# A change to a kernel

A Trainium2 kernel in Tile. Each change is traced through the code before it is run; then its result is given, and at the end why.

## The inputs

The reference program's inputs, by name, type and shape:

~~~text
x: float32 [8, 2048, 64]
adj: int32 [2048, 2048]
L0_gnn_W: float32 [64, 64]
L0_gnn_a: float32 [128, 1]
L0_gnn_node_weights: float32 [2048]
L0_gnn_node_bias: float32 [2048]
L0_gnn_ln_gamma: float32 [64]
L0_gnn_ln_beta: float32 [64]
L1_gnn_w0: float32 [1, 1]
L1_gnn_b0: float32 [1]
L1_gnn_wa: float32 [64]
L1_gnn_ba: float32 [64]
L2_gnn_W_self: float32 [64, 64]
L2_gnn_b_self: float32 [64]
L2_gnn_W_neigh: float32 [64, 64]
L2_gnn_b_neigh: float32 [64]
L2_gnn_ln_gamma: float32 [64]
L2_gnn_ln_beta: float32 [64]
L3_gnn_Wh: float32 [4, 64, 64]
L3_gnn_bh: float32 [4, 64]
L3_gnn_Wo: float32 [64, 256]
L3_gnn_bo: float32 [64]
L3_gnn_gamma: float32 [64]
L3_gnn_beta: float32 [64]
~~~

## The kernel

This version passes the check below. Parts that the changes do not touch are left out, as marked.

~~~python
from contextlib import ExitStack
import concourse.bass as bass
import concourse.tile as tile
from concourse import mybir
from concourse.masks import make_identity
from concourse._compat import with_exitstack
F32 = mybir.dt.float32
BF16 = mybir.dt.bfloat16
F16 = mybir.dt.float16
FP8 = mybir.dt.float8e4
I32 = mybir.dt.int32
U32 = mybir.dt.uint32
# ... lines 13 to 15 left out
PSUM = bass.MemoryType.PSUM
P = 128
# ... lines 18 to 24 left out
def kernel_body(ctx: ExitStack, tc: tile.TileContext, ins: dict, out: bass.AP):
    nc = tc.nc
    x, adj = ins["x"], ins["adj"]
    B, N, D = x.shape
    NT = N // P
    BD = B * D
    NP = B // 2
    CW = 512
    NCH = N // CW
    TPC = CW // P
    HN = ins["L3_gnn_Wh"].shape[0]
    GN = 64
    GB = 32
    NG = P // GN
    GS = 5
# ... lines 40 to 48 left out
    QS = [(s, x[0]) for s in range(GS) for x in blocks_of(s)]
# ... lines 50 to 54 left out
    const = ctx.enter_context(tc.tile_pool(name="const", bufs=1))
    ident = const.tile([P, P], F32, name="ident")
# ... lines 57 to 79 left out
    def transposed(dst, src, psp):
        pt = psp.tile([P, NP, P], F32, name="pt")
# ... lines 82 to 85 left out
    main = fast.enter_context(tc.tile_pool(name="main", bufs=1))
# ... lines 87 to 124 left out
    X = main.tile([P, NT, B, D], F32, name="X")
# ... lines 126 to 133 left out
    src = main.tile([P, NT, GS, NG], U32, name="src")
# ... lines 135 to 139 left out
    DENSE = 8
# ... lines 141 to 154 left out
    wp = l0.enter_context(tc.tile_pool(name="l0w", bufs=1, reuse_waits="tile"))
# ... lines 156 to 158 left out
    aw = adj_.enter_context(tc.tile_pool(name="adjw", bufs=1, reuse_waits="tile"))
    ap_ = adj_.enter_context(tc.tile_pool(name="adjp", bufs=2, reuse_waits="tile"))
    aps = adj_.enter_context(tc.tile_pool(name="adjps", bufs=2, space=PSUM, reuse_waits="tile"))
    def load(it):
        at = ap_.tile([P, N], I32, name="at", bufs=3)
# ... lines 164 to 207 left out
    def node_products(t0, wk, ps):
# ... lines 209 to 211 left out
        for q in range(HALF):
# ... lines 213 to 217 left out
            ph = ps.tile([P, NP, P], F32, name="ph", bufs=3)
# ... lines 219 to 233 left out
        for q, ph in enumerate(held):
# ... lines 235 to 251 left out
    nc.vector.tensor_copy(ident_h, ident)
    before = aw.tile([P, P], F32, name="before")
    nc.gpsimd.iota(before, pattern=[[1, P]], base=0, channel_multiplier=-1, allow_small_or_imprecise_dtypes=True)
# ... lines 255 to 270 left out
    for c, ends_of in enumerate(([b for _, b in WINDOWS[:-1]], [a for a, _ in WINDOWS[1:]])):
# ... lines 272 to 276 left out
    for it in range(NT):
        at = ats.pop(it) if it in ats else load(it)
        nc.scalar.dma_start(X[:, it], x[:, it * P:(it + 1) * P, :].rearrange("b p d -> p b d"))
        on = ap_.tile([P, N], BF16, name="on")
        nc.scalar.activation(on, at, AF.Sign, bias=minus_half, accum_out=deg[:, it:it + 1])
# ... lines 282 to 284 left out
        for c in range(NCH if it < DENSE else 0):
            pt = aps.tile([P, TPC, P], F32, name="pt")
            for k in range(TPC):
                j0 = (c * TPC + k) * P
                nc.tensor.matmul(pt[:, k], on[:, j0:j0 + P], ident_bf, start=True, stop=True)
            nc.scalar.activation(ET[:, c * TPC:(c + 1) * TPC, it * P:(it + 1) * P], pt, AF.Relu, saturate=False)
# ... lines 291 to 315 left out
        nc.scalar.activation(apart, node_half, AF.Abs, scale=2.0, bias=ends[:, it:it + 1])
        nc.vector.tensor_scalar(SelT[:, it], apart, deg[:, it:it + 1], None, op0=ALU.is_lt, saturate=False)
        pl = plist[:, 1:1 + GS * NG * (SL + 1)].rearrange("p (g l) -> p g l", l=SL + 1)
        ps = plist[:, CW // 2:CW // 2 + GE].rearrange("p (s n) -> p s n", n=P)
        for s in range(GS):
# ... lines 321 to 323 left out
        for k in range(GN // GB):
            of = [q for q, x in enumerate(QS) if x[1] == k]
            nc.scalar.activation(Sel[:, it, :, of[0]:of[-1] + 1].rearrange("p g q n -> p q g n"),
                                 ps.rearrange("p s (g k n) -> p s g k n", k=GN // GB, n=GB)[:, FIRST_OF[k]:LAST_OF[k] + 1, :, k],
                                 AF.Copy, saturate=False)
        at_ = ap_.tile([P, GS, NG], F32, name="at_")
        nc.vector.tensor_tensor(at_, place.unsqueeze(2).to_broadcast(at_.shape),
                                pl[:, :, SL].rearrange("p (s g) -> p s g", g=NG), ALU.subtract)
        hit = ap_.tile([P, GS * NG, SL], F32, name="hit")
# ... lines 333 to 337 left out
        nc.vector.tensor_scalar(src[:, it], at_, -1.0, float(N), op0=ALU.mult, op1=ALU.add)
# ... lines 339 to 341 left out
    wk = l0.enter_context(tc.tile_pool(name="l0k", bufs=2, reuse_waits="tile"))
    ps_e = l0.enter_context(tc.tile_pool(name="l0pse", bufs=2, space=PSUM, reuse_waits="tile"))
    ps_o = l0.enter_context(tc.tile_pool(name="l0pso", bufs=3, space=PSUM, reuse_waits="tile"))
    ps_w = l0.enter_context(tc.tile_pool(name="l0psw", bufs=1, space=PSUM, reuse_waits="tile"))
    held, zs, stats = {}, {}, {}
    def fetch(it):
        hs = wk.tile([P, GS * NG, B, D], F32, name="hs")
        for s in range(GS):
            for g in range(NG):
                gather(hs[:, s * NG + g].rearrange("p b d -> p (b d)"), htab0, it, s, g)
        selTf = wk.tile([P, GE], F32, name="selTf")
        nc.scalar.activation(selTf, SelT[:, it], AF.Copy)
        self_ = wk.tile([P, NG, NQ, GB], F32, name="self_")
        nc.scalar.activation(self_, Sel[:, it], AF.Copy)
        s1g = wk.tile([P, NG, B], F32, name="s1g")
        nc.vector.tensor_tensor(s1g, S1[:, it].unsqueeze(1).to_broadcast(s1g.shape),
                                group.unsqueeze(2).to_broadcast(s1g.shape), ALU.mult)
        pe = ps_e.tile([P, GS, NG * B], F32, name="pe")
        for s in range(GS):
            nc.tensor.matmul(pe[:, s], selTf[:, s * P:(s + 1) * P], s1g.rearrange("p g b -> p (g b)"), start=True, stop=True)
        held[it] = hs, self_, pe
    def weights(it):
        hs, self_, pe = held[it]
        wm = wk.tile([P, GS * NG, B], F32, name="wm")
        nc.vector.tensor_tensor(wm, pe.rearrange("p s (g b) -> p (s g) b", b=B), hs[:, :, :, 0], ALU.add)
        w = ps_w.tile([P, GS * NG, B], F32, name="w")
# ... lines 368 to 371 left out
    def weigh(it):
# ... lines 373 to 375 left out
        for n, ss in enumerate(TOGETHER):
            for s in ss:
                own = slice(s * NG, (s + 1) * NG)
# ... lines 379 to 389 left out
    def divide(it):
# ... lines 391 to 394 left out
        for b in range(B):
            nc.scalar.activation(z[:, b], z[:, b], AF.Copy, scale=rd[:, b:b + 1])
# ... lines 397 to 411 left out
    def normalise(it):
        rstd, nmr = stats.pop(it)
        own = slice(it % 2 * B, it % 2 * B + B)
        normed([X[:, it]], (rstd[:, own], nmr[:, own]))
    engines = {mybir.EngineType.PE, mybir.EngineType.Activation, mybir.EngineType.DVE, mybir.EngineType.Pool}
    with tc.manual_schedule(engines=engines):
        fetch(0)
        for k in range(NT + 3):
            if k + 1 < NT:
                fetch(k + 1)
            if k < NT:
                weights(k)
            if 1 <= k <= NT:
                divide(k - 1)
# ... lines 426 to 438 left out
    with ExitStack() as l1:
        wp = l1.enter_context(tc.tile_pool(name="l1w", bufs=1, reuse_waits="tile"))
        wk = l1.enter_context(tc.tile_pool(name="l1k", bufs=2, reuse_waits="tile"))
        pa = l1.enter_context(tc.tile_pool(name="l1pa", bufs=8, space=PSUM, reuse_waits="tile"))
# ... lines 443 to 456 left out
        R = wp.tile([P, NT, 3, 2, 2, HB * D], BF16, name="R")
        AT_ONCE = 4
        def make_rows(t0, pw):
            fs = []
            for t in range(t0, t0 + AT_ONCE):
                f = pw.tile([P, B, D], F32, name="f", bufs=AT_ONCE + 1)
                nc.scalar.activation(f, X[:, t], AF.Exp, scale=w0, bias=bb)
                fs.append(f)
            for f in fs:
                nc.scalar.activation(f, f, AF.Ln, bias=ones_col)
            for t, f in zip(range(t0, t0 + AT_ONCE), fs):
# ... lines 468 to 474 left out
                pieces = [R[:, t, q].rearrange("p h a n -> p (h a n)") for q in range(3)]
                nc.gpsimd.tensor_copy(pieces[0], rf)
                rest = pw.tile([P, 2 * BD], F32, name="rest")
                nc.vector.tensor_tensor(rest, rf, pieces[0], ALU.subtract)
                nc.scalar.copy(pieces[1], rest)
                nc.gpsimd.tensor_tensor(pieces[2], rest, pieces[1], ALU.subtract)
# ... lines 481 to 499 left out
        FIRST = 3
        sums = {}
        with tc.tile_pool(name="l1r", bufs=2, reuse_waits="tile") as pw:
# ... lines 503 to 509 left out
        for it in range(FIRST):
            finish(it, sums[it])
        gk = l1.enter_context(tc.tile_pool(name="l1g", bufs=8, reuse_waits="tile"))
        quads = [(it, c) for it in range(NT - 1, DENSE - 1, -1) for c in range(len(TOGETHER))]
        rss, selfs = {}, {}
        def fetch(n):
            if n < len(quads):
                it, c = quads[n]
                rss[n] = {}
                for s in TOGETHER[c]:
                    for g in range(NG):
                        rss[n][s, g] = gk.tile([P, 2, BD], F32, name="rs")
                        gather(rss[n][s, g].rearrange("p h n -> p (h n)"), rtab, it, s, g)
# ... lines 523 to 536 left out
        fetch(0)
        fetch(1)
        steps = [(it, jt) for it in range(FIRST, DENSE) for jt in range(NT)]
        LATE, EARLY = 10, 4
        n = 0
        for k, (it, jt) in enumerate(steps):
# ... lines 543 to 547 left out
            while n < len(quads) and n * (len(steps) - LATE - EARLY) <= (k - LATE) * len(quads):
                add_edges(n)
                fetch(n + 2)
                n += 1
    xtab = dram.tile([N + 1, BD], F32, name="xtab")
    ytab = dram.tile([N + 1, BD], F32, name="ytab")
    no_row(xtab)
    no_row(ytab)
    f3w = fast.enter_context(tc.tile_pool(name="f3w", bufs=1, reuse_waits="tile"))
    recs = f3w.tile([P, NT, B], F32, name="recs")
    last_recs = f3w.tile([P, HN, B], F32, name="last_recs")
    RD = 2 * HN * NP
    recT = f3w.tile([RD, P], F32, name="recT")
    few = f3w.tile([RD, NT], F32, name="few")
    early = ExitStack()
    hp = early.enter_context(tc.tile_pool(name="f3h", bufs=1, reuse_waits="tile"))
# ... lines 564 to 569 stand in the diff
    xTs = {}
    mean_row = f3w.tile([P, P], F32, name="mean_row")
    nc.vector.memset(mean_row, 1.0 / (B * P))
    shift = f3w.tile([P, 1], F32, name="shift")
    keep = f3w.tile([P, 2], F32, name="keep")
    nc.vector.memset(keep[:, 0:1], 1.0)
    nc.vector.memset(keep[:, 1:2], 0.0)
    for k in range(2):
# ... lines 578 to 583 stand in the diff
        xTs[it] = hp.tile([P, NP * P], F32, name="xT", bufs=2)
        nc.scalar.activation(xTs[it], px.rearrange("p a n -> p (a n)"), AF.Identity, scale=keep[:, 0:1], bias=keep[:, 1:2])
    G = hp.tile([P, HN, P], F32, name="G")
    AT = hp.tile([P, HN, P], F32, name="AT")
    WoT = hp.tile([P, HN, P], F32, name="WoT")
    blocks = {}
    def load_weights(h):
        wb = hp.tile([P, P], F32, name=f"wb{h}")
        nc.gpsimd.memset(wb, 0.0)
        ob = hp.tile([P, P], F32, name=f"ob{h}")
        nc.gpsimd.memset(ob, 0.0)
        for k in range(2):
            half = slice(k * D, (k + 1) * D)
            nc.sync.dma_start(wb[half, half], ins["L3_gnn_Wh"][h])
            nc.sync.dma_start(ob[half, half], ins["L3_gnn_Wo"][:, h * D:(h + 1) * D])
        blocks[h] = wb, ob
    def prepare(h):
        wb, ob = blocks[h]
        for k in range(2):
            half = slice(k * D, (k + 1) * D)
            nc.vector.tensor_scalar(wb[half, half], wb[half, half], wb[half, k * D:k * D + 1], None, op0=ALU.subtract)
        pg = misc([P, P])
        nc.tensor.matmul(pg, wb, wb, start=True, stop=True)
        nc.vector.tensor_copy(G[:, h], pg)
        pw = misc([P, 2, P])
        nc.tensor.transpose(pw[:, 0], wb, ident)
        nc.tensor.transpose(pw[:, 1], ob, ident)
# ... lines 611 to 614 left out
    self_sc = hp.tile([P, HN], F32, name="self_sc")
    def own_scores(h):
        pu = misc([P, NP * P])
        nc.tensor.matmul(pu, G[:, h], xTs[0], start=True, stop=True)
        nc.vector.scalar_tensor_tensor(pu, pu, 1.0, xTs[0], op0=ALU.mult, op1=ALU.mult, accum_out=self_sc[:, h:h + 1])
    def set_shifts():
        pm = misc([P, HN])
        nc.tensor.matmul(pm, mean_row, self_sc, start=True, stop=True)
        nc.vector.tensor_scalar(self_sc, pm, -1.0, LEVEL, op0=ALU.mult, op1=ALU.add)
        for h in range(HN):
            for k in range(2):
                row = slice(k * D, k * D + 1)
                nc.vector.tensor_copy(G[row, h, row], self_sc[row, h:h + 1])
    with ExitStack() as l2:
        wp = l2.enter_context(tc.tile_pool(name="l2w", bufs=1, reuse_waits="tile"))
        wk = l2.enter_context(tc.tile_pool(name="l2k", bufs=2, reuse_waits="tile"))
        ps_m = l2.enter_context(tc.tile_pool(name="l2pm", bufs=2, space=PSUM, reuse_waits="tile"))
        Wsn = wp.tile([P, 2, P], F32, name="Wsn")
        nc.gpsimd.memset(Wsn, 0.0)
        for k, w in enumerate(("L2_gnn_W_self", "L2_gnn_W_neigh")):
# ... lines 635 to 651 left out
        with ExitStack() as turned:
            tk = turned.enter_context(tc.tile_pool(name="l2t", bufs=2, reuse_waits="tile"))
            ps = turned.enter_context(tc.tile_pool(name="l2ps", bufs=2, space=PSUM, reuse_waits="tile"))
            pa = turned.enter_context(tc.tile_pool(name="l2py", bufs=2, space=PSUM, reuse_waits="tile"))
            for t in turns:
                xT = tk.tile([P, NP, P], F32, name="xT")
                transposed(xT, X[:, t], ps)
                py = pa.tile([P, NP, 2, P], F32, name="py")
                for p in range(NP):
                    nc.tensor.matmul(py[:, p].rearrange("p a n -> p (a n)"), xT[:, p],
# ... lines 662 to 664 left out
                nc.scalar.copy(y, py[:, :, 1])
# ... lines 666 to 671 left out
                nc.scalar.copy(mid, rest)
                nc.gpsimd.tensor_tensor(lo, rest, mid, ALU.subtract)
                nc.vector.tensor_tensor(X[:, t], X[:, t], over(b2, [P, B, D]), ALU.add)
        gk = l2.enter_context(tc.tile_pool(name="l2g", bufs=8, reuse_waits="tile"))
        pa = l2.enter_context(tc.tile_pool(name="l2pa", bufs=4, space=PSUM, reuse_waits="tile"))
        pz = l2.enter_context(tc.tile_pool(name="l2pz", bufs=2, space=PSUM, reuse_waits="tile"))
        sums, rss, selfs, shown = {}, {}, {}, []
# ... lines 679 to 689 left out
        def scaled(to, v, stats, k, b):
            rstd, nmr = stats
            own = slice(k * B + b, k * B + b + 1)
            nc.scalar.activation(to[:, b], v[:, b], AF.Identity, scale=rstd[:, own], bias=nmr[:, own])
        def both(v, stats, k, b, on_dve):
            rstd, nmr = stats
            for i, b_ in enumerate((b, b + 1, b + B // 2, b + B // 2 + 1)):
                own = slice(k * B + b_, k * B + b_ + 1)
# ... lines 698 to 704 left out
        def chain(ts, st, left):
# ... lines 706 to 709 left out
            for k, t in enumerate(ts):
# ... lines 711 to 732 left out
            for k, t in enumerate(ts):
# ... lines 734 to 775 left out
        def fetch(n):
            if n < len(quads):
                it, c = quads[n]
                rss[n] = {}
                for s in TOGETHER[c]:
                    for g in range(NG):
                        rss[n][s, g] = gk.tile([P, BD], F32, name="rs")
                        gather(rss[n][s, g], ytab, it, s, g)
# ... lines 784 to 794 left out
        beside = {**{2 + 4 * h: (prepare, h) for h in range(HN)}, 64: (turn_nodes, 0),
                  **{72 + 8 * h: (own_scores, h) for h in range(HN)}, 104: (set_shifts,)}
        steps = [(it, jt) for it in range(DENSE) for jt in range(NT)]
        LATE, EARLY = 18, 10
        engines = {mybir.EngineType.PE, mybir.EngineType.Activation, mybir.EngineType.DVE, mybir.EngineType.Pool}
        with tc.manual_schedule(engines=engines):
            fetch(0)
            fetch(1)
# ... lines 803 to 805 left out
            for k, (it, jt) in enumerate(steps):
# ... lines 807 to 813 left out
                if k in beside:
                    f, *a = beside[k]
# ... lines 816 to 818 left out
                while n < len(quads) and n * (len(steps) - LATE - EARLY) <= (k - LATE) * len(quads):
                    add_edges(n)
                    fetch(n + 2)
                    n += 1
            while chains:
                advance()
    ptab = dram.tile([N, 3 * BD], BF16, name="ptab")
    ktab = dram.tile([N + 1, BE], F32, name="ktab")
    no_row(ktab)
    utab = dram.tile([NT, P, BD], F32, name="utab")
    dtab = dram.tile([NT, RD, P], F32, name="dtab")
    itab = dram.tile([NT, RD, P], F32, name="itab")
    bo = rows("bo", ins["L3_gnn_bo"], f3w)
# ... lines 832 to 842 stand in the diff
                nc.gpsimd.memset(hb[:, :, end:end + 1], 1.0)
        Us, os, xss, xsTs, ws, pos, h2s, zs, dTs, Rs, hTs = ({} for _ in range(11))
        def quarters(W, v, hs):
            pq = ps_s.tile([P, 2, 2, 2, P], F32, name="pscore")
            for n, h in enumerate(hs):
                for k in range(2):
                    own = slice(k * D, (k + 1) * D)
                    for j in range(2):
                        to = own if j == 0 else slice((1 - k) * D, (2 - k) * D)
                        nc.tensor.matmul(pq[to, j, n].rearrange("p a n -> p (a n)"), W[own, h, own],
                                         v(h)[own, 2 * j:2 * j + 2].rearrange("p a n -> p (a n)"), start=True, stop=True)
            return pq
        def sides(it, h0):
            pu = quarters(G, lambda h: xTs[it].rearrange("p (a n) -> p a n", n=P), (h0, h0 + 1))
            if h0 == 0:
                Us[it] = wk.tile([P, NP, HN, P], F32, name="U")
            U = Us[it].rearrange("p (j a) h n -> p j a h n", j=2)
            nc.scalar.copy(U[:, :, :, h0], pu[:, :, 0])
            nc.vector.tensor_copy(U[:, :, :, h0 + 1], pu[:, :, 1])
        TURN = (0, 2, 1, 4, 3)
        steps = [(it, g, s) for it in range(NT) for g in range(NG) for s in TURN]
        OPEN, CLOSE = (0, 2), (1, 3)
        def fetch(k):
# ... lines 866 to 877 stand in the diff
            pscore = ps_s.tile([P, 2, CW], F32, name="pscore")
            xsT = xsTs.pop(k)
            for p in range(NP):
                for k_ in range(2):
                    half = slice(k_ * D, (k_ + 1) * D)
                    f0 = p * HN * ni
                    nc.tensor.matmul(pscore[:, k_, f0:f0 + HN * ni].rearrange("p (h i) -> p h i", i=ni),
                                     xsT[half, p], Us[it][half, p, :, i0:i0 + ni], start=True, stop=True)
            w = ws[k] = wk.tile([P, 2, NP, HN, ni], F32, name="w", bufs=4)
            nc.scalar.activation(w.rearrange("p k a h i -> p k (a h i)"), pscore[:, :, 0:NP * HN * ni], AF.Exp)
            edge = Sel[:, it, g].rearrange("p q n -> p (q n)")[:, FROM[s]:FROM[s] + ni].unsqueeze(1).to_broadcast([P, NP * 2 * HN, ni])
            wt = w.rearrange("p k a h i -> p (k a h) i")
            nc.vector.scalar_tensor_tensor(wt, wt, 3.0e38, edge, op0=ALU.min, op1=ALU.mult)
        def back(k):
            it, g, s = steps[k]
            xs, w = xss.pop(k), ws.pop(k)
            for blk, a, b in blocks_of(s):
                if s == OPEN[blk]:
                    pos[it, g, blk] = ps_o.tile([P, NP, HN, GB], F32, name="po")
                po = pos[it, g, blk]
                for p in range(NP):
                    for k_ in range(2):
                        half = slice(k_ * D, (k_ + 1) * D)
                        f0 = p * P + k_ * D
                        nc.tensor.matmul(po[half, p, :, a - blk * GB:b - blk * GB], xs[:, f0:f0 + D],
                                         w[:, k_, p, :, a - WINDOWS[s][0]:b - WINDOWS[s][0]],
                                         start=(s == OPEN[blk] and p == 0), stop=(s == CLOSE[blk] and p == NP - 1))
            for blk, a, b in blocks_of(s):
                if s == CLOSE[blk]:
                    if (g, blk) == (0, 0):
                        os[it] = wk.tile([P, HN, NP, P], F32, name="o", bufs=1)
                    nc.vector.tensor_copy(os[it][:, :, :, node_block(g, blk)].rearrange("p h a i -> p a h i"), pos.pop((it, g, blk)))
            if (g, s) == (NG - 1, TURN[-1]) and it < NT - 1:
                rows_of = dtab[it].rearrange("(k n) i -> k (n i)", k=2)
                for k_ in range(2):
                    nc.sync.dma_start(rows_of[k_:k_ + 1], os[it][k_ * D:k_ * D + 1].rearrange("p h a i -> p (h a i)"))
                dTs[it] = wk.tile([2 * HN * NP, P], F32, name="dT")
                nc.sync.dma_start(dTs[it], dtab[it])
        def invert(it):
# ... lines 917 to 922 left out
            R = Rs[it] = wk.tile([P, HN, 2, 2, P], F32, name="R", bufs=1)
# ... lines 924 to 928 left out
        def last_invert(it):
            pd = ps_s.tile([P, 2, CW], F32, name="pscore")
            for h in range(HN):
                for p in range(NP):
                    for k in range(2):
                        half = slice(k * D, (k + 1) * D)
                        n = h * NP + p
                        nc.tensor.matmul(pd[:, k, n:n + 1], os[it][half, h, p], keep[half, 1:2], start=True, stop=True)
# ... lines 937 to 941 left out
        def through_w(it, h0):
# ... lines 943 to 945 left out
            nc.scalar.copy(z.rearrange(flat), pn.rearrange(flat))
            nc.vector.scalar_tensor_tensor(z.rearrange(flat), z.rearrange(flat), 0.2, z.rearrange(flat), op0=ALU.mult, op1=ALU.max)
        def divide(it, h0):
            z = zs[it, h0].rearrange("p j h a n -> p j h (a n)")
            nc.vector.tensor_tensor(z, z, Rs[it][:, h0:h0 + 2].rearrange("p h j a n -> p j h (a n)"), ALU.mult)
        def wo_all(it):
            ph = ps_s.tile([P, 2, CW], F32, name="pscore")
            for h in range(HN):
                z = zs[it, h - h % 2]
                for k in range(2):
                    own = slice(k * D, (k + 1) * D)
                    for j in range(2):
                        to = own if j == 0 else slice((1 - k) * D, (2 - k) * D)
                        nc.tensor.matmul(ph[to, j, 0:2 * P], WoT[own, h, own],
                                         z[own, j, h % 2].rearrange("p a n -> p (a n)"), start=(h == 0), stop=(h == HN - 1))
            hTs[it] = wk.tile([P, 2, 2, P], F32, name="hT", bufs=1)
            nc.scalar.copy(hTs[it].rearrange("p j a n -> p j (a n)"), ph[:, :, 0:2 * P])
# ... lines 963 to 973 stand in the diff
            eng.tensor_tensor(hb[:, :, 1:1 + P].rearrange("p a (k d) -> p a k d", d=D), h2s[it].rearrange("p (a k) d -> p a k d", k=2),
                              over(bo, [P, NP, 2, D]), ALU.add)
            nc.sync.dma_start(ktab[it * P:(it + 1) * P, :], hb.rearrange("p a e -> p (a e)"))
# ... lines 977 to 985 stand in the diff
        def add_head(it, h, ph):
            dst = wk.tile([P, B, D], F32, name="h2h" if h else "h2a", bufs=1)
            nc.vector.tensor_tensor(dst, ph.rearrange("p a (k d) -> p (a k) d", k=2), along(last_recs[:, h]), ALU.mult)
            if h == 0:
                h2s[it] = dst
            elif h < HN - 1:
                nc.vector.tensor_tensor(h2s[it], h2s[it], dst, ALU.add)
            else:
                so_far = h2s[it]
                h2 = h2s[it] = wk.tile([P, B, D], F32, name="h2")
                HB = B // 2
                nc.vector.tensor_tensor(h2[:, 0:HB], so_far[:, 0:HB], dst[:, 0:HB], ALU.add)
                for k in range(2):
                    nc.vector.tensor_tensor(h2[:, HB + 1 - k::2], so_far[:, HB + k::2], dst[:, HB + k::2], ALU.add)
# ... lines 1000 to 1010 stand in the diff
            hp3 = wk.tile([P, 3, BD], BF16, name="hp3")
            rest = wk.tile([P, BD], F32, name="rest", bufs=1)
            nc.scalar.copy(hp3[:, 0], h2f)
            nc.vector.tensor_tensor(rest, h2f, hp3[:, 0], ALU.subtract)
            nc.scalar.copy(hp3[:, 1], rest)
            eng.tensor_tensor(hp3[:, 2], rest, hp3[:, 1], ALU.subtract)
            nc.sync.dma_start(ptab[it * P:(it + 1) * P, :], hp3.rearrange("p k n -> p (k n)"))
            eng.tensor_tensor(X[:, it], X[:, it], over(b3, [P, B, D]), ALU.add)
        nodes_of = {}
        U2 = [f3w.tile([P, NP, 2, P], F32, name=f"U2_{k}") for k in range(2)]
        bar = f3w.tile([P, NG, GN // GB, B, GB], BF16, name="bar")
        def make_bar():
# ... lines 1023 to 1025 left out
            nc.vector.tensor_tensor(not_own, ident[:, 0:GN], ident[:, GN:P], ALU.add)
            nc.vector.tensor_scalar(not_own, not_own, -1.0, -NEG, op0=ALU.add, op1=ALU.mult)
            nc.vector.memset(bar, 0.0)
            for g in range(NG):
                own = slice(g * GN, (g + 1) * GN)
                for k in range(GN // GB):
                    nc.vector.tensor_copy(bar[own, g, k], not_own[own, k * GB:(k + 1) * GB].unsqueeze(1).to_broadcast([GN, B, GB]))
        def node_side(it, pool, **kw):
            hi = pool.tile([P, 3, BD], BF16, name="hi")
            nc.sync.dma_start(hi.rearrange("p k n -> p (k n)"), ptab[it * P:(it + 1) * P, :])
            for k in range(2):
                half = slice(k * D, (k + 1) * D)
                nc.sync.dma_start(U2[it % 2][half, :, k], utab[it, half, :].rearrange("p (a n) -> p a n", n=P))
            selTb = pool.tile([P, 2, P], BF16, name="selTb")
            nc.scalar.activation(selTb.rearrange("p s n -> p (s n)"), SelT[:, it, MID * P:(MID + 2) * P], AF.Copy)
            self_ = pool.tile([P, NG, 2, GB], F32, name="self_", **kw)
# ... lines 1042 to 1080 stand in the diff
            through_w(t, 0)
            through_w(t, 2)
            last_invert(t)
            turn_back(t - 1)
# ... lines 1085 to 1091 stand in the diff
    with ExitStack() as fifth:
        fp = fifth.enter_context(tc.tile_pool(name="f5w", bufs=1, reuse_waits="tile"))
        gk = fifth.enter_context(tc.tile_pool(name="f5g", bufs=9, reuse_waits="tile"))
        fk = fifth.enter_context(tc.tile_pool(name="f5k", bufs=2, reuse_waits="tile"))
        ps_t = fifth.enter_context(tc.tile_pool(name="f5pst", bufs=2, space=PSUM, reuse_waits="tile"))
        ps_s = fifth.enter_context(tc.tile_pool(name="f5pss", bufs=2, space=PSUM, reuse_waits="tile"))
        ps_e = fifth.enter_context(tc.tile_pool(name="f5pse", bufs=1, space=PSUM, reuse_waits="tile"))
        ps_o = fifth.enter_context(tc.tile_pool(name="f5pso", bufs=1, space=PSUM, reuse_waits="tile"))
        g3 = rows("g3", ins["L3_gnn_gamma"], fp)
        for it in range(2):
# ... lines 1102 to 1107 left out
        hss, hsTs, pes, ws, wxs, zs, stats, sums = ({} for _ in range(8))
        def fetch(u):
            it, s = units[u]
            hs = hss[u] = gk.tile([P, NG, B, E], F32, name="hs")
            for g in range(NG):
                gather(hs[:, g].rearrange("p b e -> p (b e)"), ktab, it, s, g)
        def pairs(v):
            return v.rearrange("p g (a k) e -> p g a (k e)", k=2)[:, :, :, 1:1 + P]
        def turn(u):
            it, s = units[u]
            hs = hss[u]
            if s in BY_ROWS:
                hi, _, selTb = nodes_of[it]
                pe = pes[u] = ps_e.tile([P, NG, B, D], F32, name="pe")
                for q in range(3):
                    for g in range(NG):
                        nodes = slice(g * GN, (g + 1) * GN)
                        nc.tensor.matmul(pe[:, g].rearrange("p b d -> p (b d)"), selTb[nodes, s - MID],
                                         hi[nodes, q], start=(q == 0), stop=(q == 2))
                return
            hsT = hsTs[u] = fk.tile([P, NG, NP, P], F32, name="hsT", bufs=3)
            for g in range(NG):
                pt = ps_t.tile([P, NP, P], F32, name="pt")
                for p in range(NP):
                    nc.tensor.transpose(pt[:, p], pairs(hs)[:, g, p], ident)
                nc.scalar.copy(hsT[:, g], pt)
        def score(u):
            it, s = units[u]
            if s in BY_ROWS:
                hs = hss[u]
                pr = fk.tile([P, NG, B, D], F32, name="pr", bufs=1)
                sc = fk.tile([P, NG * B], F32, name="sc")
                nc.vector.tensor_tensor(pr.rearrange("p g (a k) d -> p g a (k d)", k=2),
                                        pes.pop(u).rearrange("p g (a k) d -> p g a (k d)", k=2), pairs(hs), ALU.mult)
                nc.vector.tensor_reduce(sc, pr.rearrange("p k b d -> p (k b) d"), AX.X, ALU.add)
                ws[u] = fk.tile([P, NG * B], F32, name="w_mid")
                nc.scalar.activation(ws[u], sc, AF.Exp, bias=shift)
                return
            k = blocks_of(s)[0][0]
            hsT = hsTs.pop(u)
            U = U2[it % 2]
            pscore = ps_s.tile([P, NG, B, GB], F32, name="ps2")
            for g in range(NG):
                nc.tensor.matmul(pscore[:, g].rearrange("p b i -> p (b i)"), SelT[:, it, s * P:(s + 1) * P],
                                 bar[:, g, k].rearrange("p b i -> p (b i)"), start=True, stop=False)
                for p in range(NP):
                    nc.tensor.matmul(pscore[:, g, 2 * p:2 * p + 2], hsT[:, g, p], U[:, p, :, node_block(g, k)],
                                     start=False, stop=(p == NP - 1))
            ws[u] = fk.tile([P, NG, B, GB], F32, name="w2", bufs=3)
            nc.scalar.activation(ws[u].rearrange("p g b i -> p (g b i)"), pscore.rearrange("p g b i -> p (g b i)"), AF.Exp, bias=shift)
# ... lines 1158 to 1171 left out
        def back(u):
            it, s = units[u]
            if s == ORDER[0]:
                sums[it] = ps_o.tile([P, 2, CW], F32, name="po")
            po = sums[it][:, :, 0:B // 2 * E].rearrange("p j (b e) -> p j b e", e=E)
            hs, w = hss.pop(u), ws.pop(u)
            if s == MID:
                self_, wx = nodes_of[it][1], wxs.pop(u)
                for k in range(GN // GB):
                    first, last = s == BEGIN[k], s == END[k]
                    for j in range(2):
                        for g in range(NG):
                            nc.tensor.matmul(po[node_block(g, k), j].rearrange("p b e -> p (b e)"), self_[:, g, k],
                                             wx[:, g, j * B // 2:(j + 1) * B // 2].rearrange("p b e -> p (b e)"), start=first, stop=last)
                return
            k = blocks_of(s)[0][0]
            for t in range(B):
                j, b = divmod(t, B // 2)
                for g in range(NG):
                    nc.tensor.matmul(po[node_block(g, k), j, b], w[:, g, t], hs[:, g, t], start=(s == BEGIN[k] and b == 0),
                                     stop=(s == END[k] and b == B // 2 - 1))
        def divide(it):
# ... lines 1194 to 1214 left out
        def solve(t0):
            n = 2 if t0 < PAIRED else 1
            of = triples.pop(t0).rearrange("p n a (k m) -> p (n a k) m", m=3)
            var, rstd, tmp, nmr = (small.tile([P, n * B], F32, name=f"ln_{k}{n}") for k in "vrtm")
            nc.vector.scalar_tensor_tensor(var, of[:, :, 2], 1.0 / D, eps.to_broadcast(var.shape), op0=ALU.mult, op1=ALU.add)
            inv_sqrt(rstd, var, tmp)
            nc.vector.scalar_tensor_tensor(nmr, of[:, :, 1], -1.0, rstd, op0=ALU.mult, op1=ALU.mult)
            stats[t0] = rstd, nmr
        def normalise(it, b0=0, b1=B):
            t0 = it - it % 2 if it < PAIRED else it
            rstd, nmr = stats[t0]
            for b in range(b0, b1):
# ... lines 1227 to 1230 left out
                else:
                    nc.scalar.activation(v, v, AF.Identity, scale=r, bias=n)
# ... lines 1233 to 1250 left out
        def look():
# ... lines 1252 to 1262 left out
            pc = ps_t.tile([P, NT], F32, name="pt")
# ... lines 1264 to 1271 left out
        FIRST, TURNED, SCORED = range(3)
        regular = {
            FIRST: {6: [(divide, 0)], 11: [(divide, 1)], 17: [(with_gamma, 0), (with_x, 0)], 19: [(with_gamma, 1)]},
            TURNED: {14: [(normalise, 0, 0, H)], 16: [(normalise, 0, H), (normalise, 1, 0, H)], 18: [(normalise, 1, H)],
# ... lines 1276 to 1279 left out
        last_pair = {
            FIRST: {6: [(divide, 0)], 11: [(divide, 1)], 14: [(with_gamma, 0), (with_x, 0)], 15: [(with_gamma, 1)]},
            TURNED: {13: [(normalise, 0)], 14: [(normalise, 1)], 17: [(normalise, 0), (store, 0)], 18: [(normalise, 1), (store, 1)]},
# ... lines 1283 to 1285 left out
        alone = {
            FIRST: {6: [(divide, 0)]},
            TURNED: {},
# ... lines 1289 to 1292 left out
        def beside(when, u):
            for plan, t in plans:
                for f, n, *a in plan[when].get(u - t * PER, ()):
                    f(t + n, *a)
        PER = GS
        AHEAD = 5
        last = len(units) - 1
        with tc.manual_schedule(engines=engines):
            for u in range(AHEAD):
                fetch(u)
            turn(0)
            turn(1)
            score(0)
            for u in range(len(units) + 6):
                beside(FIRST, u)
                if u + AHEAD <= last:
                    fetch(u + AHEAD)
                if u + 2 <= last:
                    turn(u + 2)
                beside(TURNED, u)
                if u <= last:
                    weigh(u)
                if u + 1 <= last:
                    score(u + 1)
                beside(SCORED, u)
                if 1 <= u <= last + 1:
                    back(u - 1)
                if u == 2 * PER:
                    look()
                if u % PER == 1 and 1 < u // PER + 1 < NT:
                    nodes_of[u // PER + 1] = node_side(u // PER + 1, fk, bufs=2)
        many_recs(0, recs)
        pb = ps_t.tile([1, 10], F32, name="pt")
# ... lines 1326 to 1331 left out
    with tc.If(bad > 0), ExitStack() as anyway:
        main = anyway.enter_context(tc.tile_pool(name="gmain", bufs=1))
        small = anyway.enter_context(tc.tile_pool(name="gsmall", bufs=2))
        neg_id_bf = main.tile([P, P], BF16, name="neg_id_bf")
        nc.vector.tensor_scalar_mul(neg_id_bf, ident, NEG)
        minus_id = main.tile([P, P], F32, name="minus_id")
        nc.vector.tensor_scalar_mul(minus_id, ident, -1.0)
# ... lines 1339 to 1342 left out
        X = main.tile([P, NT, B, D], F32, name="X")
# ... lines 1344 to 1347 left out
        MT = main.tile([P, NT, N], FP8, name="MT")
# ... lines 1349 to 1353 left out
        with tc.tile_pool(name="adjp", bufs=3) as ap_, tc.tile_pool(name="adjps", bufs=4, space=PSUM) as aps:
            for it in range(NT):
                at = ap_.tile([P, N], I32, name="at")
# ... lines 1357 to 1360 left out
                for c in range(NCH):
                    pt = aps.tile([P, TPC, P], F32, name="pt")
                    for k in range(TPC):
                        j0 = (c * TPC + k) * P
                        nc.tensor.matmul(pt[:, k], off[:, j0:j0 + P], ident_bf, start=True, stop=True)
                    dst = MT[:, c * TPC:(c + 1) * TPC, it * P:(it + 1) * P]
                    if c % 2:
                        nc.scalar.activation(dst, pt, AF.Copy, saturate=False)
                    else:
                        nc.vector.tensor_copy(dst, pt, saturate=False)
                own = ap_.tile([P, P], F32, name="own")
                nc.vector.tensor_tensor(own, at[:, it * P:(it + 1) * P], ident, ALU.add)
# ... lines 1373 to 1379 left out
            for c in range(NCH):
                pr = aps.tile([1, TPC, P], F32, name="pt")
                for k in range(TPC):
                    it = c * TPC + k
                    nc.tensor.matmul(pr[:, k], lone[:, it:it + 1], ident, start=True, stop=True)
                nc.vector.tensor_copy(lone_row[:, c * CW:(c + 1) * CW], pr.rearrange("p k n -> p (k n)"))
        def layer_norm(chunks, pool, gamma=None, beta=None):
# ... lines 1387 to 1389 left out
            for c, v in enumerate(chunks):
# ... lines 1391 to 1402 left out
            for c, v in enumerate(chunks):
# ... lines 1404 to 1407 left out
        with ExitStack() as l0:
# ... lines 1409 to 1411 left out
            ps = l0.enter_context(tc.tile_pool(name="l0ps", bufs=4, space=PSUM))
# ... lines 1413 to 1426 left out
            for t in range(NT):
# ... lines 1428 to 1432 left out
                ph = ps.tile([P, NP, P], F32, name="pt")
# ... lines 1434 to 1446 left out
            pm8 = ps.tile([B, P], F32, name="pt")
# ... lines 1448 to 1450 left out
            pmb = ps.tile([P, B], F32, name="pt")
# ... lines 1452 to 1464 left out
            pc = ps.tile([1, NP, 2, D], F32, name="pt")
# ... lines 1466 to 1471 left out
            for b in range(B):
# ... lines 1473 to 1475 left out
                    pf = ps.tile([P, TPC, P], F32, name="pt")
# ... lines 1477 to 1500 left out
                if k == 1:
                    for c in range(NCH):
                        pt = ps.tile([P, TPC, P], F32, name="pt")
# ... lines 1504 to 1519 left out
        with ExitStack() as l1:
            wp = l1.enter_context(tc.tile_pool(name="l1w", bufs=1))
            wk = l1.enter_context(tc.tile_pool(name="l1k", bufs=2))
            ps = l1.enter_context(tc.tile_pool(name="l1ps", bufs=3, space=PSUM))
# ... lines 1524 to 1530 left out
            R = wp.tile([P, NT, 2, 2, HB * D], F32, name="R")
# ... lines 1532 to 1550 left out
            for h in range(2):
# ... lines 1552 to 1554 left out
                for q in range(HB * D // P):
                    pm = ps.tile([P, P], F32, name="pm")
# ... lines 1557 to 1559 left out
                    pb = ps.tile([P, P], F32, name="pm")
# ... lines 1561 to 1585 left out
        with ExitStack() as l2:
            wp = l2.enter_context(tc.tile_pool(name="l2w", bufs=1))
            wk = l2.enter_context(tc.tile_pool(name="l2k", bufs=2))
            ps = l2.enter_context(tc.tile_pool(name="l2ps", bufs=2, space=PSUM))
# ... lines 1590 to 1601 left out
            for t in range(NT):
                xT = wk.tile([P, NP, P], F32, name="xT")
# ... lines 1604 to 1628 left out
        with ExitStack() as l3:
# ... lines 1630 to 1633 left out
            ps_s = l3.enter_context(tc.tile_pool(name="l3pss", bufs=3, space=PSUM))
            ps_o = l3.enter_context(tc.tile_pool(name="l3pso", bufs=2, space=PSUM))
            ps_m = l3.enter_context(tc.tile_pool(name="l3psm", bufs=1, space=PSUM))
            def misc(shape):
                return ps_m.tile(shape, F32, name="pm")
            M = wp.tile([P, NT, N], FP8, name="M")
# ... lines 1640 to 1643 left out
            for it in range(NT):
                for c in range(NCH):
                    pd = ps_s.tile([P, TPC, P], F32, name="pscore")
                    for q in range(TPC):
                        nc.tensor.matmul(pd[:, q], MT[:, c * TPC + q, it * P:(it + 1) * P], ident_bf, start=True, stop=True)
                    dst = M[:, it, c * CW:(c + 1) * CW]
# ... lines 1650 to 1669 left out
            bias = wp.tile([D, HN + 1], F32, name="bias")
# ... lines 1671 to 1677 left out
            sides = []
# ... lines 1679 to 1685 left out
            def prepare(u, b, h):
                hs, hm = sides[u % 2]
                if h == 0 and b % 2 == 0:
                    xT = wp.tile([P, N], F32, name="xT")
                    for c in range(NCH):
                        px = misc([P, TPC, P])
# ... lines 1692 to 1696 left out
                hp, hk = divmod(min(h, HN - 1), 2)
                k = b % 2
                for t in range(0, NT, 8):
                    ph = misc([P, 8, D])
# ... lines 1701 to 1703 left out
                            nc.tensor.matmul(ph[:, q], state["xT"][k * D:(k + 1) * D, ts],
                                             WhT[k * D:(k + 1) * D, h * D:(h + 1) * D], start=True, stop=True)
# ... lines 1706 to 1735 left out
            def attend(u, b, h):
                hs, hm = sides[u % 2]
                hp, hk = divmod(min(h, HN - 1), 2)
                if h == HN:
                    state["O"] = wp.tile([P, NT, D], F32, name="O")
                for c in range(NCH):
                    cs = slice(c * CW, (c + 1) * CW)
                    po = ps_o.tile([P, CW], F32, name="po")
                    for jt in range(NT):
                        pscore = ps_s.tile([P, CW], F32, name="pscore")
# ... lines 1746 to 1755 left out
                    if h < HN:
                        ph = misc([D, CW])
# ... lines 1758 to 1799 left out
    shape = inputs["x"].shape
# ... lines 1801 to 1805 left out
~~~

## The check

Each version is built for the chip and then run in the instruction-level simulator with its race detector on. The run must end, and the outputs must be finite and agree with the reference within bounds. A version can fail by a data race, a semaphore race, a deadlock, NaN or inf, wrong values, a read of memory that it has not written, or a refusal by the build. The simulator fills memory that was never written with NaN and refuses most reads of bytes that still belong to an earlier tile. Tile gives a tile its slot at its first write; tiles of one tag take their slots in the order in which the code first writes them, while other ready work may be reordered; a deadlock over slots is found when the kernel is built. The race detector takes semaphore waits and drains, with what follows from them, as order. Queue order serves between TensorE's matmuls and transposes, except in the row-tile case below; on another engine it does not order a compute instruction's write after an earlier compute instruction's read, whatever the distance. It also counts as data races, when nothing orders them, two engines on one PSUM bank and 32-partition quadrant, reads included; two matmuls from different row tiles of one tiling mode into one bank and quadrant; and two Pool instructions in which different Q7 cores both read or both write the same 16 partitions, the cores being counted from each operand's start partition. A wait on an engine's compute instruction covers its earlier compute instructions. Most reads of SBUF or PSUM bytes last written under another tensor's name are refused, padding included.

## Change 1, to the kernel above

~~~diff
--- before.py
+++ after.py
@@ -564,6 +564,17 @@
     ps_m = None
     def misc(shape):
         return ps_m.tile(shape, F32, name="pm")
+    in_heads = False
+    def flipped(srcs):
+        pt = ps_t.tile([P, 2, 2, NP, D], F32, name="pt")
+        for n, of in enumerate(srcs):
+            for p in range(NP):
+                for k in range(2):
+                    half = slice(k * D, (k + 1) * D)
+                    nc.tensor.transpose(pt[:, k, n, p], of(p)[half], ident[half, half])
+        return pt
+    def unflipped(v):
+        return v.rearrange("p a (k n) -> p k a n", k=2)
     ones_x = [hp.tile([P, B, D], F32, name=f"Xo{k}") for k in range(3)]
     for Xo in ones_x:
         nc.gpsimd.memset(Xo[:, :, 0:1], 1.0)
@@ -578,6 +589,12 @@
         nc.vector.memset(keep[k * D:k * D + 1, 0:1], 0.0)
         nc.vector.memset(keep[k * D:k * D + 1, 1:2], 1.0)
     def turn_nodes(it):
+        if in_heads:
+            pt = flipped([lambda p: X[:, it, 2 * p:2 * p + 2, :].rearrange("p b d -> p (b d)")])
+            xTs[it] = hp.tile([P, NP * P], F32, name="xT", bufs=2)
+            nc.scalar.activation(xTs[it].rearrange("p (a k n) -> p k a n", a=NP, k=2), pt[:, :, 0], AF.Identity,
+                                 scale=keep[:, 0:1], bias=keep[:, 1:2])
+            return
         px = misc([P, NP, P])
         for p in range(NP):
             nc.tensor.transpose(px[:, p], X[:, it, 2 * p:2 * p + 2, :].rearrange("p b d -> p (b d)"), ident)
@@ -832,11 +849,10 @@
     b3 = rows("b3", ins["L3_gnn_beta"], f3w)
     with early, ExitStack() as heads:
         wk = heads.enter_context(tc.tile_pool(name="f3s", bufs=2, reuse_waits="tile"))
-        gk = heads.enter_context(tc.tile_pool(name="f3g", bufs=11, reuse_waits="tile"))
+        gk = heads.enter_context(tc.tile_pool(name="f3g", bufs=10, reuse_waits="tile"))
         ps_t = heads.enter_context(tc.tile_pool(name="f3pst", bufs=1, space=PSUM, reuse_waits="tile"))
         ps_s = heads.enter_context(tc.tile_pool(name="f3pss", bufs=2, space=PSUM, reuse_waits="tile"))
         ps_o = heads.enter_context(tc.tile_pool(name="f3pso", bufs=2, space=PSUM, reuse_waits="tile"))
-        ps_m = heads.enter_context(tc.tile_pool(name="f3psm", bufs=1, space=PSUM, reuse_waits="tile"))
         hbs = [wk.tile([P, NP, 2 * E], F32, name=f"hb{k}", bufs=1) for k in range(2)]
         for hb in hbs:
             for end in (0, 2 * E - 1):
@@ -866,12 +882,12 @@
             it, g, s = steps[k]
             xss[k] = gk.tile([P, BD], F32, name="xs")
             gather(xss[k], xtab, it, s, g)
-        def turn(k):
-            pt = ps_t.tile([P, NP, P], F32, name="pt")
-            for p in range(NP):
-                nc.tensor.transpose(pt[:, p], xss[k][:, p * P:(p + 1) * P], ident)
-            xsTs[k] = wk.tile([P, NP, P], F32, name="xsT", bufs=3)
-            nc.scalar.copy(xsTs[k], pt)
+        def turn(two):
+            pt = flipped([lambda p, xs=xss[k]: xs[:, p * P:(p + 1) * P] for k in two])
+            xsT = wk.tile([P, 2 * NP, P], F32, name="xsT")
+            nc.scalar.copy(unflipped(xsT), pt.rearrange("p k s a n -> p k (s a) n"))
+            for n, k in enumerate(two):
+                xsTs[k] = xsT[:, n * NP:(n + 1) * NP]
         def score(k):
             it, g, s = steps[k]
             i0, ni = g * GN + WINDOWS[s][0], WINDOWS[s][1] - WINDOWS[s][0]
@@ -963,11 +979,9 @@
             nc.sync.dma_start(utab[it], hTs[it].rearrange("p j a n -> p (j a n)"))
         def turn_back(it):
             hT = hTs.pop(it)
-            ph = misc([P, NP, P])
-            for p in range(NP):
-                nc.tensor.transpose(ph[:, p], hT[:, p // 2, p % 2], ident)
+            ph = flipped([lambda p: hT[:, p // 2, p % 2]])
             h2s[it] = wk.tile([P, B, D], F32, name="h2")
-            nc.scalar.copy(h2s[it].rearrange("p b d -> p (b d)"), ph.rearrange("p a n -> p (a n)"))
+            nc.scalar.copy(unflipped(h2s[it].rearrange("p (a c) d -> p a (c d)", c=2)), ph[:, :, 0])
             with_bo(it, nc.gpsimd)
         def with_bo(it, eng):
             hb = hbs[it % 2]
@@ -977,9 +991,9 @@
             if it == 0:
                 sq = wk.tile([P, BD], F32, name="h2h", bufs=1)
                 nc.scalar.activation(sq, h2s[it].rearrange("p b d -> p (b d)"), AF.Square, accum_out=shift)
-        def wo_products(it, h, pool=None):
+        def wo_products(it, h):
             z = zs[it, h - h % 2]
-            ph = pool.tile([P, NP, P], F32, name="pscore") if pool else misc([P, NP, P])
+            ph = ps_s.tile([P, NP, P], F32, name="pscore")
             for p in range(NP):
                 nc.tensor.matmul(ph[:, p], z[:, p // 2, h % 2, p % 2], WoT[:, h], start=True, stop=True)
             return ph
@@ -1000,11 +1014,9 @@
                 with_bo(it, nc.vector)
         def turn_last(it):
                 h2 = h2s[it]
-                ph = misc([P, NP, P])
-                for p in range(NP):
-                    nc.tensor.transpose(ph[:, p], h2[:, 2 * p:2 * p + 2].rearrange("p b d -> p (b d)"), ident)
+                ph = flipped([lambda p: h2[:, 2 * p:2 * p + 2].rearrange("p b d -> p (b d)")])
                 hTs[it] = wk.tile([P, 2, 2, P], F32, name="hT", bufs=1)
-                nc.scalar.copy(hTs[it].rearrange("p j a n -> p (j a n)"), ph.rearrange("p a n -> p (a n)"))
+                nc.scalar.copy(unflipped(hTs[it].rearrange("p j a n -> p (j a) n")), ph[:, :, 0])
                 nc.sync.dma_start(utab[it], hTs[it].rearrange("p j a n -> p (j a n)"))
         def pieces(it, eng=nc.gpsimd):
             h2f = h2s[it].rearrange("p b d -> p (b d)")
@@ -1042,39 +1054,44 @@
             q = QS.index((MID, 0))
             nc.scalar.activation(self_, Sel[:, it, :, q:q + 2], AF.Copy)
             return hi, self_, selTb
-        beside = {
-            0: [(wo_all, -2)], 1: [(sides, 1, 0)], 2: [(through_w, -1, 0)], 3: [(invert, -1)], 4: [(through_w, -1, 2)],
-            5: [(turn_back, -2)], 6: [(sides, 1, 2)], 7: [(pieces, -2), (turn_nodes, 2)], 8: [(divide, -1, 0)], 9: [(divide, -1, 2)],
-        }
-        PER = NG * GS
+        QUARTERS = [(through_w, -1, 0), (through_w, -1, 2), (sides, 1, 0), (sides, 1, 2), (wo_all, -1)]
+        TURNED = {0: (turn_back, -2), 2: (turn_nodes, 2)}
+        beside = {1: [(pieces, -2), (invert, -1)], 3: [(divide, -1, 0), (divide, -1, 2)]}
+        PER = NG * GS // 2
         engines = {mybir.EngineType.PE, mybir.EngineType.Activation, mybir.EngineType.DVE, mybir.EngineType.Pool}
-        AHEAD = 7
+        AHEAD = 8
         with tc.manual_schedule(engines=engines):
+            def call(of, f, t, *a):
+                if 0 <= of + t < (NT if t > 0 else NT - 1):
+                    f(of + t, *a)
+            in_heads = True
             for h in range(0, HN, 2):
                 sides(0, h)
             turn_nodes(1)
             for k in range(AHEAD):
                 fetch(k)
-            turn(0)
-            turn(1)
-            score(0)
-            for k in range(len(steps) + 1):
-                if k + AHEAD < len(steps):
-                    fetch(k + AHEAD)
-                if k + 2 < len(steps):
-                    turn(k + 2)
-                it, j = divmod(k, PER)
-                for f, t, *a in beside.get(j, ()):
-                    if 0 <= it + t < (NT if t > 0 else NT - 1):
-                        f(it + t, *a)
-                if k + 1 < len(steps):
-                    score(k + 1)
-                if k:
-                    back(k - 1)
-                if k == 3:
+            turn((0, 1))
+            for m in range(len(steps) // 2):
+                it, j = divmod(m, PER)
+                two = (2 * m, 2 * m + 1)
+                for k in two:
+                    if k + AHEAD < len(steps):
+                        fetch(k + AHEAD)
+                if 2 * m + 2 < len(steps):
+                    turn((2 * m + 2, 2 * m + 3))
+                for k in two:
+                    score(k)
+                if j in TURNED:
+                    call(it, *TURNED[j])
+                call(it, *QUARTERS[j])
+                for of in beside.get(j, ()):
+                    call(it, *of)
+                for k in two:
+                    back(k)
+                if m == 1:
                     make_bar()
-                if k == 2 * PER + 7:
-                    pm = misc([P, 1])
+                if m == 2 * PER + 3:
+                    pm = ps_t.tile([P, 2, 2, NP, D], F32, name="pt")[:, 0, 0, 0, 0:1]
                     nc.tensor.matmul(pm, mean_row, shift, start=True, stop=True)
                     nc.vector.tensor_scalar(shift, pm, -1.0, LEVEL, op0=ALU.mult, op1=ALU.add)
             t = NT - 1
@@ -1085,7 +1102,7 @@
             ph = wo_products(t, 0)
             add_head(t, 0, ph)
             for h in range(1, HN):
-                add_head(t, h, wo_products(t, h, ps_s))
+                add_head(t, h, wo_products(t, h))
             turn_last(t)
             pieces(t - 1, nc.vector)
             pieces(t, nc.vector)
~~~

### Trace

1. Hunks, in order.
   - Hunk 1 adds `in_heads = False`, `flipped` (PSUM tag `pt`, shape `[P, 2, 2, NP, D]`) and `unflipped`.
   - Hunk 2 gives `turn_nodes` a branch through `flipped`.
   - Hunk 3 cuts `f3g` from 11 to 10 slots and removes the `f3psm` pool.
   - Hunk 4 makes `turn` work on two steps, with one `xsT` tile of `[P, 2 * NP, P]` in the pool's 2 slots.
   - Hunks 5 to 7 move `turn_back`, `wo_products` and `turn_last` off `misc`.
   - Hunk 8 rewrites the schedule: five pair trips per node tile, `AHEAD = 8`, and `pm` in `ps_t`.
   - Hunk 9 drops an argument in the tail.

2. Sizes. `pq` is `[P, 2, 2, 2, P]` beside its twin `[P, 2, CW]` with CW = 512. `half = slice(k * D, (k + 1) * D)` over two halves of 128 gives D = 64. `quarters` takes 2 pairs for each of two j, so NP = 4, B = 8 and BD = 512. `h` pairs to HN = 4, since the schedule calls `through_w` with 0 and 2.

3. PSUM banks. `pt` is 2·2·4·64·4 = 4096 bytes, two banks with one slot. `pscore` is 4096 bytes twice, four banks. `po` is 4·4·32·4 = 2048 bytes twice, two banks. The sum is 8 of 8. Before it was 1 + 4 + 2 + 1 = 8, so the pools fit.

4. Do the row tiles of `flipped` meet in one bank? The input `of(p)[half]` starts at partition 0 or 64, so k names the row tile. The output `pt[:, k, n, p]` has k stride 2·4·64·4 = 2048 bytes: k = 0 always writes the first bank and k = 1 the second. Per the Trainium skill's PSUM page, writes from different row tiles of one tiling mode into one bank and quadrant collide. The layout with k outermost closes this.

5. Operand shapes. `of(p)[half]` is [64, 128] and `ident[half, half]` is a [64, 64] identity starting on the same partitions. The output is [128, 64], fp32 in and out. Each transpose writes its own 64 columns and nothing accumulates, so cleared bits do no harm.

6. Do values land where the old code put them? Output column n of half k is source partition k·64 + n. `unflipped` views the destination as `p a (k n) -> p k a n`, so that value goes to column k·64 + n of block a.
   - In `turn`, `p k s a n -> p k (s a) n` merges s (stride 256) with a (stride 64) evenly. Block s·4 + a is then cut as `xsT[:, n * NP:(n + 1) * NP]`. `xs=xss[k]` binds each source at once.
   - In `turn_nodes`, `(a k n)` splits 512 as 4·2·64; `keep` stays per partition.
   - In `turn_back`, `(a c) d -> p a (c d)` gives [P, 4, 128], the same order as the flat copy.
   - `turn_last` writes `(j a)` blocks, the same four.
   Values agree.

7. Is unwritten PSUM read? One-source calls write only n = 0 and read `pt[:, :, 0]`. `pm` reads the one column its matmul wrote. Nothing else is touched.

8. `ps_m` after hunk 3. `turn_nodes(0)` runs in l2 at k = 64 with `in_heads` False and the l2 pool open. `in_heads = True` is set in the same function body later, so later calls take the new branch. Printed heads code no longer calls `misc`. The insides of `through_w`, `invert` and `last_invert` are partly left out; no printed line of them shows `misc`.

9. `xs` slots. Before the loop `fetch` takes 0 to 7. Trip m = 0 takes 8 and 9: ten tiles, ten slots. Trip m = 1 takes 10 and 11, the slots of 0 and 1, whose last reader `back` ran in trip 0. Trip m = 10 takes 28 and 29, the slots of 18 and 19, finished in trip 9. At the last trip no fetch is issued. SBUF changes by −2048 for `xs` and by 8192 − 6144 = +2048 for `xsT`: no growth.

10. `xsT` slots. Pair 2 is written in trip 1 over pair 0, which `score` read in trip 0. The Scalar copy waits only for earlier PE work. `ws` holds two live tiles in four slots.

11. Could the single `pt` slot stall? In trip j = 0 PE issues `turn`, two scores, then `turn_back` transposes. The last wait for the Scalar copy of `xsT`, which is earlier in Scalar order than anything depending on `turn_back`. The same holds at j = 2 for `turn_nodes`, and at m = 13 for `pm`, which is read by DVE. No cycle forms.

12. Schedule by data, for node tile it.
    - j0: `turn_back(it-2)`, `through_w(it-1,0)`.
    - j1: `through_w(it-1,2)`, `pieces(it-2)`, `invert(it-1)`, then `back` of steps 2 and 3.
    - j2: `turn_nodes(it+2)`, `sides(it+1,0)`.
    - j3: `sides(it+1,2)`, both divides.
    - j4: `wo_all(it-1)`.
    The one-slot `o` is first written by the back of step index 2 (s = 1), in j1. PE's reads of `os[it-1]` through `through_w` come earlier in j0 and j1. `dTs[it-1]` was requested at the last back of the previous tile, before `invert`.

13. One-slot `hT`: `wo_all(it-1)` writes it at j4; `turn_back(it-2)` read the old one at j0. The next read by `turn_back` is at the following j0. `R` is written at j1 after the previous tile's divides at j3. `h2s[it-2]` is written at j0 and read by `pieces` at j1.

14. `xT` in two slots: `turn_nodes(2)` at it = 0, j2 takes the slot of `xTs[0]`, read only by `own_scores` and `sides(0, ·)`. `xTs[1]` stays for `sides(1, 2)` at j3. In tile 1, `turn_nodes(3)` takes that slot after those reads. `U[it+1]` takes the slot of `U[it-1]`, whose scores are done; all four heads exist before the next tile's first score.

15. Ends. At the last tile NT−1, `call` allows `through_w(NT-2)`, `invert(NT-2)` and `wo_all(NT-2)`, refuses `sides(NT)`, and runs `pieces(NT-3)`. The tail then calls `turn_back(t - 1)`, whose `hT` exists, and `turn_last(t)`. `shift` is accumulated by `turn_back(0)` at it = 2, j0 (m = 10) and used at m = 13.

16. PSUM reuse between engines. `turn_back` writes `pt` only after the prior reader's release. `wo_products` now takes its first tile from `ps_s`, 2048 bytes in a 4096-byte slot, under a tag whose readers release it. Pool work keeps its operands and full partition starts.

17. Weighing. No step found a fault. The riskiest new access is the pair of half-height transposes writing `pt` from two row tiles; it is closed by `pt = ps_t.tile([P, 2, 2, NP, D], F32, name="pt")` with k outermost, one bank per row tile. Next is the ten-slot gather ring, which holds exactly ten live tiles. What remains open is the left-out insides of `through_w`, `invert` and `last_invert`. The forecast is that the version passes.

Verdict before the run: it passes the check (chance of passing: 86 in 100).

### Result

The version passed the check. It also gave the right result on a Trainium2 chip.

## Why change 1 passed

A near version failed with a data race:

~~~text
PsumBankConflict: PSUM bank conflict (core 0): PE WRITE(pt_8035) and the earlier PE WRITE(pt_8035) both use PSUM bank 0, partitions 0-31, and nothing orders them: the earlier instruction is PE instruction #4006 and engine PE is only synchronized with PE instructions through #3989. PSUM collision: two Tensor Engine matmuls from different row tiles (stationary operands at SBUF partitions 0 and 64, tiling mode 64x128) write the same PSUM bank quadrant (partitions 0-127 and 0-127) without ordering. The PE array runs different row tiles of one tiling mode concurrently; on trn2 this is NRT error 1004 (PSUM_COLLISION) at 4 or more fp32 columns per matmul and silently wrong sums at 1-2 columns.
[cut]
~~~

From that version to this one (the hunks that bear on the fault; 8 others are left out):

~~~diff
--- before.py
+++ after.py
@@ -564,13 +564,16 @@
     ps_m = None
     def misc(shape):
-        return ps_m.tile(shape, F32, name="pt" if halves else "pm")
-    halves = False
-    def turn_over(dst, src):
-        for p in range(NP):
-            if not halves:
-                nc.tensor.transpose(dst[:, p], src(p), ident)
-            for k in range(2 if halves else 0):
-                half = slice(k * D, (k + 1) * D)
-                nc.tensor.transpose(dst[:, p, half], src(p)[half], ident[half, half])
+        return ps_m.tile(shape, F32, name="pm")
+    in_heads = False
+    def flipped(srcs):
+        pt = ps_t.tile([P, 2, 2, NP, D], F32, name="pt")
+        for n, of in enumerate(srcs):
+            for p in range(NP):
+                for k in range(2):
+                    half = slice(k * D, (k + 1) * D)
+                    nc.tensor.transpose(pt[:, k, n, p], of(p)[half], ident[half, half])
+        return pt
+    def unflipped(v):
+        return v.rearrange("p a (k n) -> p k a n", k=2)
     ones_x = [hp.tile([P, B, D], F32, name=f"Xo{k}") for k in range(3)]
     for Xo in ones_x:
@@ -587,6 +590,13 @@
         nc.vector.memset(keep[k * D:k * D + 1, 1:2], 1.0)
     def turn_nodes(it):
+        if in_heads:
+            pt = flipped([lambda p: X[:, it, 2 * p:2 * p + 2, :].rearrange("p b d -> p (b d)")])
+            xTs[it] = hp.tile([P, NP * P], F32, name="xT", bufs=2)
+            nc.scalar.activation(xTs[it].rearrange("p (a k n) -> p k a n", a=NP, k=2), pt[:, :, 0], AF.Identity,
+                                 scale=keep[:, 0:1], bias=keep[:, 1:2])
+            return
         px = misc([P, NP, P])
-        turn_over(px, lambda p: X[:, it, 2 * p:2 * p + 2, :].rearrange("p b d -> p (b d)"))
+        for p in range(NP):
+            nc.tensor.transpose(px[:, p], X[:, it, 2 * p:2 * p + 2, :].rearrange("p b d -> p (b d)"), ident)
         xTs[it] = hp.tile([P, NP * P], F32, name="xT", bufs=2)
         nc.scalar.activation(xTs[it], px.rearrange("p a n -> p (a n)"), AF.Identity, scale=keep[:, 0:1], bias=keep[:, 1:2])
@@ -841,8 +851,7 @@
         wk = heads.enter_context(tc.tile_pool(name="f3s", bufs=2, reuse_waits="tile"))
         gk = heads.enter_context(tc.tile_pool(name="f3g", bufs=10, reuse_waits="tile"))
-        ps_t = heads.enter_context(tc.tile_pool(name="f3pst", bufs=2, space=PSUM, reuse_waits="tile"))
+        ps_t = heads.enter_context(tc.tile_pool(name="f3pst", bufs=1, space=PSUM, reuse_waits="tile"))
         ps_s = heads.enter_context(tc.tile_pool(name="f3pss", bufs=2, space=PSUM, reuse_waits="tile"))
         ps_o = heads.enter_context(tc.tile_pool(name="f3pso", bufs=2, space=PSUM, reuse_waits="tile"))
-        ps_m, halves = ps_t, True
         hbs = [wk.tile([P, NP, 2 * E], F32, name=f"hb{k}", bufs=1) for k in range(2)]
         for hb in hbs:
@@ -874,9 +883,10 @@
             xss[k] = gk.tile([P, BD], F32, name="xs")
             gather(xss[k], xtab, it, s, g)
-        def turn(k):
-            pt = misc([P, NP, P])
-            turn_over(pt, lambda p: xss[k][:, p * P:(p + 1) * P])
-            xsTs[k] = wk.tile([P, NP, P], F32, name="xsT", bufs=4)
-            nc.scalar.copy(xsTs[k], pt)
+        def turn(two):
+            pt = flipped([lambda p, xs=xss[k]: xs[:, p * P:(p + 1) * P] for k in two])
+            xsT = wk.tile([P, 2 * NP, P], F32, name="xsT")
+            nc.scalar.copy(unflipped(xsT), pt.rearrange("p k s a n -> p k (s a) n"))
+            for n, k in enumerate(two):
+                xsTs[k] = xsT[:, n * NP:(n + 1) * NP]
         def score(k):
             it, g, s = steps[k]
~~~

The easiest place to break is the half-height transposes. `of(p)[half]` starts at SBUF partition 0 or 64, so k = 0 and k = 1 are different row tiles, and each writes all 128 PSUM partitions. Two such writes may not share a bank and quadrant without ordering. That rule is in the message and on the Trainium skill's PSUM page.

`pt = ps_t.tile([P, 2, 2, NP, D], F32, name="pt")` puts k outermost. Its stride is 2·4·64·4 = 2048 bytes, one bank, so `pt[:, k, n, p]` sends row tile 0 to the first bank and row tile 64 to the second.

The near version wrote `nc.tensor.transpose(dst[:, p, half], src(p)[half], ident[half, half])` into a `[P, NP, P]` tile. That tile is 4·128·4 = 2048 bytes, so both row tiles met in one bank. Its message names exactly this: stationary operands at partitions 0 and 64, mode 64x128, both writing `pt_8035` in bank 0. It does not name the call; likely the transposes of one `turn_over`.

The two-bank `pt` fits because the pool drops to `bufs=1`: 2 + 4 + 2 = 8 banks. `unflipped` then returns column k·64 + n to its place.

The trace in hindsight. The forecast was right. Step 4 decided it, with the rule that the near version's message reports; the 2048-byte stride is the step's own count, and the message gives no stride. The recount agrees: eight PSUM banks in step 3, ten live `xs` tiles after the fetches of trip 0 in step 9, `shift` accumulated at m = 10 and used at m = 13 in step 15. Step 8 rested on left-out insides of `through_w`, `invert` and `last_invert` for not calling `misc`, and step 12 on `through_w` for its reads of `os`; the pass settles both doubts. The value remapping of step 6 is confirmed by the check and by the right result on the chip.

To carry over. When a full-height TensorE transpose or matmul is split into two halves of the input partitions, compute the byte stride between the halves' PSUM outputs. Different row tiles of one tiling mode whose writes nothing orders need different banks where they cover the same quadrants, and distinct columns of one bank are not enough.
